# A change to a kernel

A Trainium2 kernel in raw Bass. Each change is traced through the code before it is run; then its result is given, and at the end why.

## The inputs

From the reference program:

~~~python
kernel_name = 'mk_adj_resnorm_d2_adj_r2_5a2d00'
~~~

The reference program's inputs, by name, type and shape:

~~~text
x: float32 [32, 256, 512]
adj: float32 [256, 256]
L0_gnn_wq: float32 [256]
L0_gnn_wk: float32 [256]
L0_gnn_bm: float32 [256]
L1_gnn_W_lang: float32 [512, 512]
L1_gnn_W_grav: float32 [512, 512]
L1_gnn_W_V: float32 [512, 512]
L1_gnn_W_O: float32 [512, 512]
L1_gnn_gate_logit: float32 []
L1_gnn_log_sigma: float32 []
~~~

## The kernel

This version passes the check below. Parts that the changes do not touch are left out, as marked.

~~~python
from contextlib import ExitStack
import concourse.bass as bass
from concourse import mybir
F32 = mybir.dt.float32
F16 = mybir.dt.float16
ALU = mybir.AluOpType
ACT = mybir.ActivationFunctionType
AX = mybir.AxisListType
RMAX = bass.bass_isa.ReduceOp.max
P = 128
LN_EPS = 1e-5
DEG_EPS = 1e-8
NORM_EPS2 = 1e-16
SLOPE = 0.01
TOP = 4.0
LN256 = 5.545177444479562
# ... lines 17 to 26 stand in the diff
    x_v = x.rearrange("(t j) (c p) n -> t p j c n", j=2, p=P)
    out_v = out.rearrange("(t j) (c p) n -> t j p c n", j=2, p=P)
    with ExitStack() as ctx:
        def sb(name, shape, dt=F32):
            return ctx.enter_context(nc.sbuf_tensor(name, [P, *shape], dt))
        def sem(name):
            return ctx.enter_context(nc.semaphore(name))
        ident = sb("ident", [P])
        ones = sb("ones", [P])
        ident16, ones16 = sb("ident16", [P], F16), sb("ones16", [P], F16)
        neg16 = sb("neg16", [P], F16)
        mask = sb("mask", [OC, O])
# ... lines 39 to 46 stand in the diff
        qk_raw = sb("qk_raw", [CC, 2])
        knobs = sb("knobs", [2])
# ... lines 49 to 54 stand in the diff
        tiny = sb("tiny", [8])
        eps = sb("eps", [4])
        turn_q, turn_y, turn_o = sb("turn_q", [2]), sb("turn_y", [1]), sb("turn_o", [1])
        x_in = sb("x_in", [2, CC, N])
        x_res = sb("x_res", [2, CC, N])
        x_hi, x_lo = sb("x_hi", [2, CC, N], F16), sb("x_lo", [2, CC, N], F16)
        xw_hi, xw_lo = sb("xw_hi", [2, NC, OW], F16), sb("xw_lo", [2, NC, OW], F16)
# ... lines 62 to 77 left out
        ht_hi, ht_lo = sb("ht_hi", [DC, 2 * O], F16), sb("ht_lo", [DC, 2 * O], F16)
        z_hi, z_lo = sb("z_hi", [2 * DC, 2 * O], F16), sb("z_lo", [2 * DC, 2 * O], F16)
# ... lines 80 to 82 left out
        sq_g, sq_ghi, sq_glo = sb("sq_g", [4]), sb("sq_ghi", [4], F16), sb("sq_glo", [4], F16)
        diag_ghi, diag_glo = sb("diag_ghi", [2, O], F16), sb("diag_glo", [2, O], F16)
        diag_r = sb("diag_r", [4, P])
        a_l, a_g = sb("a_l", [2, OC, O]), sb("a_g", [2, OC, O])
# ... lines 87 to 89 left out
        o = sb("o", [2 * OC, N])
        o_stat, o_mv = sb("o_stat", [2 * OC, 6]), sb("o_mv", [2 * OC, 2])
        o_var, o_rstd = sb("o_var", [2 * OC]), sb("o_rstd", [2 * OC])
        wl_raw = agg_t[:].rearrange("p j c n -> p (j c n)").rearrange("p (c n) -> p c n", c=DC)
        wg_raw, wv_raw, wo_raw = y[:], o[:], h[:]
# ... lines 95 to 109 stand in the diff
        s = {n: sem(n) for n in names}
        block = ctx.enter_context(nc.Block())
# ... lines 112 to 120 left out
        def _(sp):
            sp.dma_start(adjT_raw, adjT.rearrange("(c p) o -> p c o", p=P)).then_inc(s["small_loaded"], 16)
            sp.dma_start(qk_raw[:], wqk).then_inc(s["small_loaded"], 16)
            sp.dma_start(bias_m[:], bm).then_inc(s["small_loaded"], 16)
            sp.dma_start(knobs[:, 0:1], gate).then_inc(s["small_loaded"], 16)
            sp.dma_start(knobs[:, 1:2], sigma).then_inc(s["small_loaded"], 16)
# ... lines 127 to 133 stand in the diff
                    wait(sp, s["x_lo_done"], 2 * r)
# ... lines 135 to 142 stand in the diff
                if l1:
                    for j in range(2):
                        sp.wait_ge(s["normed"], 2 * p + j + 1)
                        sp.dma_start(out_v[p, j], o[:, 2 * j:2 * j + 2, :]).then_inc(s["stored"], 16)
            pipeline(sp, step)
            sp.wait_ge(s["stored"], 32 * PAIRS)
        @block.tensor
        def _(pe):
            def product(dst, parts, skip=False, first=True):
                n = len(parts)
                for i, (ah, al, bh, bl) in enumerate(parts):
                    pe.matmul(dst, ah, bh, start=(i == 0 and first), stop=False, skip_group_check=skip)
# ... lines 155 to 167 stand in the diff
                q, r = p + 1, p + 2
                def k_rows():
                    pe.wait_ge(s["dk_done"], q + 1)
                    for j, b in ((0, 7), (1, 4)):
                        pe.wait_ge(s["xw_lo_done"], 8 * q + 8)
                        n = slice(j * NC, (j + 1) * NC)
                        pe.matmul(bank[b][:], ones16[:], dk_hi[:, n, :].rearrange("p a n -> p (a n)"),
                                  start=True, stop=False)
                        pe.matmul(bank[b][:], ones16[:], dk_lo[:, n, :].rearrange("p a n -> p (a n)"),
# ... lines 177 to 198 stand in the diff
                            if l0:
                                pe.wait_ge(s["t_done"], 2 * q + 2)
# ... lines 201 to 214 stand in the diff
                        rows = slice(k * P, (k + 1) * P)
                        pe_last = product(bank[k][:], [(ht_hi[:, d, rows], ht_lo[:, d, rows],
# ... lines 217 to 223 stand in the diff
                            pe.matmul(halves[6 + j][:, c, :], neg16[:], diag_ghi[:, j, :],
                                      start=False, stop=False, skip_group_check=True)
# ... lines 226 to 232 stand in the diff
                    pe.matmul(bank[0][:], ones[:], diag_r[:].rearrange("p a n -> p (a n)"),
                              start=True, stop=True).then_inc(s["r_mm"], 1)
                if l0:
                    for k in range(8):
                        j, m = k // NC, slice((k % NC) * P, (k % NC + 1) * P)
                        b = (1, 2, 3, 0)[k % 4]
                        pe.wait_ge(s["att_lo_done"], 8 * q + 4 * j + 4)
                        if k == 0:
                            pe.wait_ge(s["xw_lo_done"], 8 * q + 8)
                        if k < 3:
                            wait(pe, s["v_lo_done"], 4 * p + k + 2)
                        elif k == 3:
                            wait(pe, s["mr_done"], 2 * p + 2)
# ... lines 246 to 265 left out
                if l1:
                    for k in range(4):
                        j, c = k // 2, slice((k % 2) * P, (k % 2 + 1) * P)
                        pe.wait_ge(s["kt_lo_done"], 2 * p + j + 1)
                        if k == 0:
                            pe.wait_ge(s["v_lo_done"], 4 * p + 4)
# ... lines 272 to 300 stand in the diff
        @block.scalar
        def _(act):
            def split_setup0():
                act.wait_ge(s["scales0"], 1)
                act.activation(wm_hi[:, :, 0:O], adjT_raw, ACT.Copy, scale=scale[:, 0:1]).then_inc(s["wm_hi_done"], 1)
# ... lines 306 to 318 stand in the diff
                def vb_tile(g):
                    j, n = g // NC, g % NC
                    act.wait_ge(s["ab_done"], 2 * q + j + 1)
                    act.wait_ge(s["uv_done"], q + 1)
                    wait(act, s["att_done"], 8 * q + g - 1)
                    act.activation(vb[:, g % 2, :], b_row[:, j, :], ACT.Copy, scale=v_col[:, j, n:n + 1])\
                       .then_inc(s["vb_done"], 1)
                def att_hi_tile(g):
                    wait(act, s["ot_mm"], 8 * q)
# ... lines 328 to 336 left out
                for g in range(8 + 3):
                    if l1 and g < 8:
                        act.wait_ge(s["z_mm"], 8 * p + g + 1)
                        act.activation(z_hi[:, g, :], bank[g % 4][:], ACT.Copy).then_inc(s["z_hi_done"], 1)
                    if l0 and g == 1:
                        ab_rows()
                    if l0 and 2 <= g < 10:
# ... lines 344 to 350 stand in the diff
                    for j in range(2):
                        act.wait_ge(s["clamp_done"], 2 * p + j + 1)
                        act.activation(a_g[:, j], a_g[:, j], ACT.Exp, scale=c_grav[:, 0:1]).then_inc(s["exp_done"], 1)
                if l0:
                    for k in range(8):
                        act.wait_ge(s["den_done"], 8 * q + k + 1)
                        act.activation(agg_t[:, k // NC, k % NC, :], bank[(1, 2, 3, 0)[k % 4]][:, 0:O], ACT.Copy,
                                       scale=den_inv[:, k:k + 1]).then_inc(s["agg_done"], 1)
                        if k >= 4 and isinstance(p, int) and p == -1:
                            wvo_hi_tile(k - 4)
                if l1:
                    for j in range(2):
                        act.wait_ge(s["kt_mm"], 2 * p + j + 1)
                        act.activation(kt_hi[:, j], halves[4 + j], ACT.Copy).then_inc(s["kt_hi_done"], 1)
                if l0:
                    wait(act, s["h_done"], 4 * q)
                    for k in range(4):
# ... lines 368 to 390 stand in the diff
            pipeline(act, step)
        @block.vector
        def _(dve):
            def scales(cols, ready, done, count):
                lo, hi = cols
                dve.wait_ge(ready, 1)
                dve.tensor_scalar(unscale[:, lo:hi], top_all[:, lo:hi], 1e-30, 1.0 / TOP, ALU.max, ALU.mult)\
                   .then_inc(s["setup_a"], 1)
                dve.wait_ge(s["setup_a"], count)
                dve.reciprocal(scale[:, lo:hi], unscale[:, lo:hi]).then_inc(done, 1)
# ... lines 401 to 407 stand in the diff
                dve.memset(xw_lo[:, :, :, O:OW], 0.0).then_inc(s["consts_set"], 1)
                dve.memset(shift[:], LN256).then_inc(s["consts_set"], 1)
                dve.wait_ge(s["small_loaded"], 80)
                dve.tensor_reduce(top_part[:, 0:1], adjT_raw, AX.XY, ALU.max, apply_absolute_value=True)
                dve.tensor_reduce(top_part[:, 1:2], qk_raw[:], AX.XY, ALU.max, apply_absolute_value=True)\
                   .then_inc(s["top0"], 1)
                dve.wait_ge(s["consts_set"], 7)
                scales((0, 2), s["top0_all"], s["scales0"], 1)
                dve.wait_ge(s["wm_hi_done"], 1)
                dve.wait_ge(s["scales0"], 1)
                dve.scalar_tensor_tensor(out=wm_lo[:, :, 0:O], in0=adjT_raw, scalar=scale[:, 0:1], in1=wm_hi[:, :, 0:O],
                                         op0=ALU.mult, op1=ALU.subtract).then_inc(s["wm_lo_done"], 1)
                dve.wait_ge(s["wqk_hi_done"], 1)
                dve.scalar_tensor_tensor(out=wm_lo[:, :, O:OW], in0=qk_raw[:], scalar=scale[:, 1:2], in1=wm_hi[:, :, O:OW],
                                         op0=ALU.mult, op1=ALU.subtract).then_inc(s["wqk_lo_done"], 1)
                dve.tensor_scalar(c_u[:], unscale[:, 1:2], 1.0, None, ALU.mult)
# ... lines 424 to 453 stand in the diff
                dve.wait_ge(s["sig_a"], 1)
                dve.tensor_scalar(tiny[:, 6:7], tiny[:, 0:1], 1.0, None, ALU.add).then_inc(s["sig_d"], 1)
                dve.wait_ge(s["sig_d"], 5)
                dve.reciprocal(tiny[:, 7:8], tiny[:, 6:7]).then_inc(s["sig_d"], 1)
                dve.wait_ge(s["sig_d"], 6)
# ... lines 459 to 468 stand in the diff
                dve.wait_ge(s["mask_cut"], 1)
            def step(p, l1, l0, new):
                q, r = p + 1, p + 2
                def den(k):
                    dve.wait_ge(s["ot_mm"], 8 * q + k + 1)
                    wait(dve, s["agg_done"], 8 * p + k + 1)
# ... lines 475 to 480 left out
                def xw_lo_tile(k):
                    dve.wait_ge(s["xw_hi_done"], 8 * r + k + 1)
                    dve.tensor_copy(qk[:, k, :], bank[late[k % 4]][:, O:OW])
                    dve.tensor_tensor(xw_lo[:, k // NC, k % NC, 0:O], bank[late[k % 4]][:, 0:O],
                                      xw_hi[:, k // NC, k % NC, 0:O], ALU.subtract).then_inc(s["xw_lo_done"], 1)
# ... lines 486 to 491 left out
                def att_tile(g):
                    j, n = g // NC, g % NC
                    dve.wait_ge(s["vb_done"], 8 * q + g + 1)
                    wait(dve, s["att_lo_done"], 8 * q + g - 1)
# ... lines 496 to 498 left out
                for g in range(8 + 2):
                    if l1 and g < 8:
                        dve.wait_ge(s["z_hi_done"], 8 * p + g + 1)
                        dve.tensor_tensor(z_lo[:, g, :], bank[g % 4][:], z_hi[:, g, :], ALU.subtract)\
                           .then_inc(s["z_lo_done"], 1)
                    if l0 and g == 1:
# ... lines 505 to 510 stand in the diff
                    for j in range(2):
                        dve.tensor_copy(x_hi[:, j], x_in[:, j]).then_inc(s["x_hi_done"], 1)
                if l1:
                    for k in range(4):
                        j, c = k // 2, k % 2
                        dve.wait_ge(s["s_mm"], 4 * p + j + 1)
# ... lines 517 to 519 left out
                    last.then_inc(s["sq_l_done"], 1)
                    dve.wait_ge(s["sq_l_done"], p + 1)
                    dve.tensor_scalar(sq_lc[:], sq_l[:], c_norm[:, 0:1], None, ALU.max).then_inc(s["sq_lc_done"], 1)
                    for k in range(4):
                        j, c = k // 2, k % 2
                        dve.wait_ge(s["s_mm"], 4 * p + 3 + j)
                        block_ = halves[6 + j][:, c, c * P:(c + 1) * P]
                        last = dve.scalar_tensor_tensor(out=diag_junk[:, 4 + k, :], in0=block_, scalar=0.5,
                                                        in1=ident[:], op0=ALU.mult, op1=ALU.mult,
# ... lines 529 to 537 stand in the diff
                        dve.tensor_scalar(diag_ghi[:, k // 2, rows], ident16[:], sq_ghi[:, k:k + 1], None, ALU.mult)
                    dve.wait_ge(s["sq_glo_done"], p + 1)
                    for k in range(4):
                        rows = slice((k % 2) * P, (k % 2 + 1) * P)
                        last = dve.tensor_scalar(diag_glo[:, k // 2, rows], ident16[:], sq_glo[:, k:k + 1], None,
                                                 ALU.mult)
                        if k % 2 == 1:
                            last.then_inc(s["diag_g_done"], 1)
                    dve.wait_ge(s["r_l_done"], p + 1)
                    for k in range(4):
                        last = dve.tensor_scalar(diag_r[:, k, :], ident[:], r_l[:, k:k + 1], None, ALU.mult)
                    last.then_inc(s["diag_r_done"], 1)
# ... lines 550 to 626 left out
                elif l0:
                    for k in range(8):
                        den(k)
                        split_wvo(k)
# ... lines 631 to 645 stand in the diff
                    dve.tensor_scalar(turn_y[:], y_stat[:, 3, 0:1], 1.0, None, ALU.mult)
                    for k in range(4):
                        last = dve.bn_aggr(y_mv[:, k, :], y_stat[:, k, :])
                    last.then_inc(s["y_mv_done"], 1)
                if l1:
                    wait(dve, s["stored"], 32 * p)
                    for k in range(4):
                        dve.wait_ge(s["o_mm"], 4 * p + k + 1)
                        dve.scalar_tensor_tensor(out=o[:, k, :], in0=bank[late[k]][:], scalar=c_out[:, 0:1],
                                                 in1=h[:, k, :], op0=ALU.mult, op1=ALU.add).then_inc(s["o_done"], 1)
                if l0:
                    dve.wait_ge(s["y_rstd_done"], q + 1)
                    dve.wait_ge(s["y_mv_done"], q + 1)
                    wait(dve, s["o_done"], 4 * q)
# ... lines 660 to 676 stand in the diff
                    dve.tensor_copy(k_hi[:], qk[:, :, 1]).then_inc(s["k_hi_done"], 1)
                    dve.wait_ge(s["k_hi_done"], r + 1)
                    dve.tensor_tensor(k_lo[:], qk[:, :, 1], k_hi[:], ALU.subtract).then_inc(s["k_lo_done"], 1)
                    for n in range(2 * NC):
                        dve.tensor_scalar(dk_hi[:, n, :], ident16[:], k_hi[:, n:n + 1], None, ALU.mult)
                    dve.wait_ge(s["k_lo_done"], r + 1)
                    for n in range(2 * NC):
                        last = dve.tensor_scalar(dk_lo[:, n, :], ident16[:], k_lo[:, n:n + 1], None, ALU.mult)
                    last.then_inc(s["dk_done"], 1)
                    dve.wait_ge(s["q_max_done"], r + 1)
                    wait(dve, s["uv_done"], r)
                    for j in range(2):
# ... lines 689 to 695 stand in the diff
                        dve.wait_ge(s["o_done"], 4 * p + k + 1)
                        dve.bn_stats(o_stat[:, k, :], o[:, k, :]).then_inc(s["o_stat_done"], 1)
                    dve.wait_ge(s["o_stat_done"], 4 * p + 4)
                    dve.tensor_scalar(turn_o[:], o_stat[:, 3, 0:1], 1.0, None, ALU.mult)
# ... lines 700 to 712 left out
        def _(pool):
# ... lines 714 to 720 left out
            def largest(cols, ready, done):
                pool.wait_ge(ready, 1)
                pool.partition_all_reduce(top_all[:, cols[0]:cols[1]], top_part[:, cols[0]:cols[1]], P, RMAX)\
                    .then_inc(done, 1)
            def cut_mask():
                pool.wait_ge(s["mask_loaded"], 16)
                pool.affine_select(out=mask[:], in_=mask[:], compare_op=ALU.not_equal, fill=0.0, base=0,
                                   pattern=[[P, OC], [-1, O]], channel_multiplier=1).then_inc(s["mask_cut"], 1)
            def step(p, l1, l0, new):
                q, r = p + 1, p + 2
                if l0:
                    wait(pool, s["ot_mm"], 8 * q)
                    for g in range(8):
                        pool.wait_ge(s["att_hi_done"], 8 * q + g + 1)
# ... lines 735 to 740 stand in the diff
                    pool.tensor_tensor(r_l[:], sq_lc[:], exponent[:], ALU.pow).then_inc(s["r_l_done"], 1)
                if new:
                    if isinstance(p, int) and p == -1:
                        largest((4, 5), s["topv"], s["topv_all"])
                    wait(pool, s["wx_mm"], 8 * r)
                    for j in range(2):
                        pool.wait_ge(s["x_hi_done"], 2 * r + j + 1)
# ... lines 748 to 765 stand in the diff
                    pool.tensor_tensor(o_var[:], o_mv[:, :, 1], eps[:], ALU.add).then_inc(s["o_var_done"], 1)
                    pool.wait_ge(s["o_var_done"], p + 1)
                    wait(pool, s["normed"], 2 * p)
# ... lines 769 to 772 left out
def kernel(**inputs):
# ... lines 774 to 777 left out
    laid = {
        "x": a["x"],
        "adj": a["adj"],
# ... lines 781 to 788 stand in the diff
        "sigma": np.broadcast_to(a["L1_gnn_log_sigma"].reshape(1, 1), (P, 1)),
    }
# ... lines 791 to 800 left out
~~~

## The check

Each version is built for the chip and then run in the instruction-level simulator with its race detector on. The run must end, and the outputs must be finite and agree with the reference within bounds. A version can fail by a data race, a semaphore race, a deadlock, NaN or inf, wrong values, a read of memory that it has not written, or a refusal by the build. The simulator fills memory that was never written with NaN and refuses most reads of bytes that still belong to an earlier tile.

## Change 1, to the kernel above

~~~diff
--- before.py
+++ after.py
@@ -17,10 +17,10 @@
 def wait(engine, semaphore, count):
     if not (isinstance(count, int) and count <= 0):
         engine.wait_ge(semaphore, count)
-def build(nc, x, adj, adjT, wqk, bm, wlT, wgT, wv, woT, gate, sigma, out):
+def build(nc, x, adj, adjT, wqk, bm, wl, wg, wv, woT, gate, sigma, out):
     B, C, N = x.shape
     O = adj.shape[0]
-    D = wlT.shape[0]
+    D = wl.shape[0]
     PAIRS = B // 2
     CC, OC, NC, DC = C // P, O // P, N // P, D // P
     assert C == O == 2 * P and N == D == 4 * P
@@ -39,8 +39,8 @@
         exponent = sb("exponent", [4])
         shift = sb("shift", [1])
         bias_m = sb("bias_m", [OC])
-        wl_hi, wl_lo = sb("wl_hi", [DC, D], F16), sb("wl_lo", [DC, D], F16)
-        wg_hi, wg_lo = sb("wg_hi", [DC, D], F16), sb("wg_lo", [DC, D], F16)
+        ul_hi, ul_lo = sb("ul_hi", [DC, D], F16), sb("ul_lo", [DC, D], F16)
+        ug_hi, ug_lo = sb("ug_hi", [DC, D], F16), sb("ug_lo", [DC, D], F16)
         wvo_hi, wvo_lo = sb("wvo_hi", [DC, D], F16), sb("wvo_lo", [DC, D], F16)
         OW = O + 2
         wm_hi, wm_lo = sb("wm_hi", [CC, OW], F16), sb("wm_lo", [CC, OW], F16)
@@ -49,6 +49,8 @@
         top_part, top_all = sb("top_part", [8]), sb("top_all", [8])
         scale = sb("scale", [8])
         unscale = sb("unscale", [8])
+        half_scale = sb("half_scale", [2])
+        top_gram = sb("top_gram", [2, 3])
         c_u, c_v, c_a, c_b = (sb(n, [1]) for n in ("c_u", "c_v", "c_a", "c_b"))
         c_grav, c_wl, c_wg, c_out = (sb(n, [1]) for n in ("c_grav", "c_wl", "c_wg", "c_out"))
         c_norm = sb("c_norm", [4])
@@ -95,15 +97,18 @@
         adjT_raw = att[:].rearrange("p a n -> p (a n)")[:, 0:CC * O].rearrange("p (c n) -> p c n", c=CC)
         bank = [ctx.enter_context(nc.psum_tensor(f"bank{i}", [P, 512], F32)) for i in range(8)]
         halves = [b[:].rearrange("p (c n) -> p c n", c=2) for b in bank]
+        wvo_bank = (7, 4, 5, 6)
+        gram_rows = (((0, 0, 0), (1, 1, 0), (3, 1, 3 * P), (2, 2, 0)),
+                     ((0, 3, 0), (1, 6, 0), (3, 6, 3 * P), (2, 2, 2 * P)))
         late = (6, 7, 4, 5)
         names = """x_loaded xr_loaded small_loaded wl_loaded wg_loaded wv_loaded wo_loaded mask_loaded stored
-            consts_set mask_cut top0 top0_all top1 top1_all topv topv_all scales0 scales1 scalev setup_a
-            setup_d setup_p wm_hi_done wqk_hi_done wl_hi_done wvo_hi_done wm_lo_done wqk_lo_done wl_lo_done
+            consts_set mask_cut top0 top0_all top_l top_l_all top_g top_g_all topv topv_all scales0 scales_l scales_g scalev half_l half_g gram_mm gram_part u_hi_done u_lo_done setup_a
+            setup_d setup_p wm_hi_done wqk_hi_done wvo_hi_done wm_lo_done wqk_lo_done
             wvo_lo_done wvo_mm sig_a sig_d
             x_hi_done x_lo_done wx_mm xw_hi_done xw_lo_done k_mm k_hi_done k_lo_done dk_done q_part_done q_max_done q_rel_done uv_done
             t_done ab_done vb_done att_done att_hi_done att_lo_done ot_mm den_done agg_done to_mm relu_done
-            y_done y_stat_done y_mv_done y_var_done y_rstd_done h_done ht_mm ht_hi_done ht_lo_done
-            z_mm z_hi_done z_lo_done s_mm sq_l_done sq_lc_done r_l_done sq_g_done sq_ghi_done sq_glo_done diag_g_done diag_r_done g_mm clamp_done
+            y_done y_odd_done y_stat_done y_mv_done y_var_done y_rstd_done h_done ht_mm ht_hi_done ht_lo_done
+            z_mm z_hi_done z_lo_done t_mm tcopy_done s_mm sq_l_done sq_lc_done r_l_done sq_g_done sq_ghi_done sq_glo_done diag_g_done diag_r_done g_mm clamp_done
             exp_done v_mm v_hi_done v_lo_done r_mm mr_done al_done dl_done sl_done ag_done dgr_done sg_done
             kl_done k_done kt_mm kt_hi_done kt_lo_done o_mm o_done o_stat_done o_mv_done o_var_done o_rstd_done
             normed""".split()
@@ -127,7 +132,8 @@
             def step(p, l1, l0, new):
                 q, r = p + 1, p + 2
                 if l0:
-                    wait(sp, s["y_done"], 4 * q)
+                    wait(sp, s["y_done"], 2 * q)
+                    wait(sp, s["y_odd_done"], 2 * q)
                     wait(sp, s["x_loaded"], 16 * (q + 1))
                     sp.dma_start(x_res[:], x_in[:]).then_inc(s["xr_loaded"], 16)
                 if new:
@@ -135,8 +141,8 @@
                     wait(sp, s["xr_loaded"], 16 * r)
                     sp.dma_start(x_in[:], x_v[r]).then_inc(s["x_loaded"], 16)
                 if isinstance(p, int) and p == -2:
-                    sp.dma_start(wl_raw, wlT.rearrange("(c p) e -> p c e", p=P)).then_inc(s["wl_loaded"], 16)
-                    sp.dma_start(wg_raw, wgT.rearrange("(c p) e -> p c e", p=P)).then_inc(s["wg_loaded"], 16)
+                    sp.dma_start(wl_raw, wl.rearrange("(c p) d -> p c d", p=P)).then_inc(s["wl_loaded"], 16)
+                    sp.dma_start(wg_raw, wg.rearrange("(c p) d -> p c d", p=P)).then_inc(s["wg_loaded"], 16)
                     sp.dma_start(wv_raw, wv.rearrange("(c p) d -> p c d", p=P)).then_inc(s["wv_loaded"], 16)
                     sp.dma_start(wo_raw, woT.rearrange("(c p) e -> p c e", p=P)).then_inc(s["wo_loaded"], 16)
                     sp.dma_start(mask[:], adj.rearrange("(c p) m -> p c m", p=P)).then_inc(s["mask_loaded"], 16)
@@ -155,13 +161,27 @@
                     pe.matmul(dst, ah, bl, start=False, stop=False, skip_group_check=skip)
                     last = pe.matmul(dst, al, bh, start=False, stop=(i == n - 1), skip_group_check=skip)
                 return last
+            def gram(kind):
+                raw = (wl_raw, wg_raw)[kind]
+                pe.wait_ge(s[("wl_loaded", "wg_loaded")[kind]], 16)
+                for i, (d, b, col) in enumerate(gram_rows[kind]):
+                    width = D - d * P
+                    if kind == 1 and i == 1:
+                        pe.wait_ge(s["xw_lo_done"], 8)
+                    for f in range(DC):
+                        last = pe.matmul(bank[b][:, col:col + width], raw[:, f, d * P:(d + 1) * P],
+                                         raw[:, f, d * P:D], start=(f == 0 and (col == 0)),
+                                         stop=(f == DC - 1), skip_group_check=True)
+                last.then_inc(s["gram_mm"], 1)
             def fuse_weights():
                 pe.wait_ge(s["wv_loaded"], 16)
                 pe.wait_ge(s["wo_loaded"], 16)
                 pe.wait_ge(s["t_done"], 2)
                 for d in range(DC):
+                    if d == DC - 1:
+                        pe.wait_ge(s["u_lo_done"], 2)
                     for f in range(DC):
-                        last = pe.matmul(bank[late[d]][:], wv_raw[:, f, d * P:(d + 1) * P], wo_raw[:, f, :],
+                        last = pe.matmul(bank[wvo_bank[d]][:], wv_raw[:, f, d * P:(d + 1) * P], wo_raw[:, f, :],
                                          start=(f == 0), stop=(f == DC - 1))
                     last.then_inc(s["wvo_mm"], 1)
             def step(p, l1, l0, new):
@@ -177,22 +197,22 @@
                                   start=False, stop=True).then_inc(s["k_mm"], 1)
                 if l0 and not l1:
                     k_rows()
+                    gram(1)
                     fuse_weights()
                 if l1:
                     for g in range(8):
-                        hi, lo = (wl_hi, wl_lo) if g < 4 else (wg_hi, wg_lo)
-                        e = slice((g % 4) * P, (g % 4 + 1) * P)
+                        hi, lo = (ul_hi, ul_lo) if g < 4 else (ug_hi, ug_lo)
+                        block_e = DC - 1 - g % 4
+                        e = slice(block_e * P, (block_e + 1) * P)
                         if g == 0:
-                            if isinstance(p, int) and p == 0:
-                                pe.wait_ge(s["wl_lo_done"], 2)
                             pe.wait_ge(s["ht_lo_done"], 4 * p + 4)
                         if g >= 4:
                             pe.wait_ge(s["z_lo_done"], 8 * p + g - 3)
                         product(bank[g % 4][:], [(hi[:, d, e], lo[:, d, e], ht_hi[:, d, :], ht_lo[:, d, :])
-                                                 for d in range(DC)]).then_inc(s["z_mm"], 1)
+                                                 for d in range(block_e + 1)]).then_inc(s["z_mm"], 1)
                         if g == 1 and l0:
                             k_rows()
-                    for k in range(4):
+                    def t_product(k):
                         kind, j = k // 2, k % 2
                         pe.wait_ge(s["z_lo_done"], 8 * p + 4 * kind + 4)
                         if k == 0:
@@ -201,14 +221,30 @@
                                 pe.wait_ge(s["xw_lo_done"], 8 * q + 8)
                             else:
                                 pe.wait_ge(s["o_done"], 4 * p)
+                        cols = slice(j * O, (j + 1) * O)
                         for c in range(OC):
                             rows = slice(j * O + c * P, j * O + (c + 1) * P)
-                            cols = slice(j * O, (j + 1) * O)
                             last = product(halves[4 + k][:, c, :],
                                            [(z_hi[:, 4 * kind + e, rows], z_lo[:, 4 * kind + e, rows],
-                                             z_hi[:, 4 * kind + e, cols], z_lo[:, 4 * kind + e, cols])
+                                             ht_hi[:, e, cols], ht_lo[:, e, cols])
                                             for e in range(DC)], skip=True, first=(c == 0))
+                        last.then_inc(s["t_mm"], 1)
+                    def add_transposed(k):
+                        kind, j = k // 2, k % 2
+                        t_copy = (a_l, a_g)[kind]
+                        pe.wait_ge(s["tcopy_done"], 4 * p + k + 1)
+                        for c in range(OC):
+                            for m in range(OC):
+                                last = pe.matmul(halves[4 + k][:, c, m * P:(m + 1) * P],
+                                                 t_copy[:, j, m, c * P:(c + 1) * P], ident[:],
+                                                 start=False, stop=True, skip_group_check=True)
                         last.then_inc(s["s_mm"], 1)
+                    t_product(0)
+                    t_product(1)
+                    t_product(2)
+                    add_transposed(0)
+                    add_transposed(1)
+                    t_product(3)
                     if isinstance(p, int) and p == 0:
                         pe.wait_ge(s["wvo_lo_done"], 4)
                     def v_product(k):
@@ -217,7 +253,10 @@
                                                         wvo_hi[:, d, :], wvo_lo[:, d, :]) for d in range(DC)])
                         pe_last.then_inc(s["v_mm"], 1)
                     v_product(0)
+                    add_transposed(2)
+                    add_transposed(3)
                     v_product(1)
+                    v_product(2)
                     for j in range(2):
                         pe.wait_ge(s["diag_g_done"], 2 * p + j + 1)
                         for c in range(OC):
@@ -226,7 +265,6 @@
                             last = pe.matmul(halves[6 + j][:, c, :], neg16[:], diag_glo[:, j, :],
                                              start=False, stop=True, skip_group_check=True)
                         last.then_inc(s["g_mm"], 1)
-                    v_product(2)
                     v_product(3)
                     pe.wait_ge(s["diag_r_done"], p + 1)
                     pe.wait_ge(s["v_lo_done"], 4 * p + 1)
@@ -272,29 +310,36 @@
                         product(bank[late[k]][:], [(kt_hi[:, j, m, c], kt_lo[:, j, m, c],
                                                       v_hi[:, 2 * j + m, :], v_lo[:, 2 * j + m, :])
                                                      for m in range(OC)]).then_inc(s["o_mm"], 1)
+                def wx_product(k):
+                    j, n = k // NC, slice((k % NC) * P, (k % NC + 1) * P)
+                    if isinstance(p, int) and p == -1 and k < 4:
+                        pe.wait_ge(s["wvo_lo_done"], 4)
+                    if k % 4 == 0:
+                        pe.wait_ge(s["x_lo_done"], 2 * r + j + 1)
+                    if k < 4:
+                        wait(pe, s["o_done"], 4 * p + k + 1)
+                    else:
+                        pe.wait_ge(s["xw_lo_done"], 8 * r + k - 3)
+                    product(bank[late[k % 4]][:, 0:OW],
+                            [(x_hi[:, j, c, n], x_lo[:, j, c, n], wm_hi[:, c, :], wm_lo[:, c, :])
+                             for c in range(CC)]).then_inc(s["wx_mm"], 1)
                 if new:
                     if isinstance(p, int) and p == -2:
                         pe.wait_ge(s["wm_lo_done"], 1)
                         pe.wait_ge(s["wqk_lo_done"], 1)
-                    for k in range(8):
-                        j, n = k // NC, slice((k % NC) * P, (k % NC + 1) * P)
-                        if isinstance(p, int) and p == -1 and k < 4:
-                            pe.wait_ge(s["wvo_lo_done"], k + 1)
-                        if k % 4 == 0:
-                            pe.wait_ge(s["x_lo_done"], 2 * r + j + 1)
-                        if k < 4:
-                            wait(pe, s["o_done"], 4 * p + k + 1)
-                        else:
-                            pe.wait_ge(s["xw_lo_done"], 8 * r + k - 3)
-                        product(bank[late[k % 4]][:, 0:OW],
-                                [(x_hi[:, j, c, n], x_lo[:, j, c, n], wm_hi[:, c, :], wm_lo[:, c, :])
-                                 for c in range(CC)]).then_inc(s["wx_mm"], 1)
+                    for k in range(4):
+                        wx_product(k)
                 if l0:
                     pe.wait_ge(s["h_done"], 4 * q + 4)
                     for d in range(DC):
                         for k in range(4):
                             last = pe.transpose(bank[d][:, k * P:(k + 1) * P], h[:, k, d * P:(d + 1) * P], ident[:])
                         last.then_inc(s["ht_mm"], 1)
+                if new:
+                    for k in range(4, 8):
+                        wx_product(k)
+                if isinstance(p, int) and p == -2:
+                    gram(0)
             pe.wait_ge(s["consts_set"], 7)
             pe.wait_ge(s["setup_p"], 5)
             pipeline(pe, step)
@@ -306,13 +351,19 @@
                 act.activation(wm_hi[:, :, O:OW], qk_raw[:], ACT.Copy, scale=scale[:, 1:2]).then_inc(s["wqk_hi_done"], 1)
                 act.activation(tiny[:, 0:1], knobs[:, 0:1], ACT.Exp, scale=-1.0)
                 act.activation(tiny[:, 1:2], knobs[:, 1:2], ACT.Exp, scale=-2.0).then_inc(s["sig_a"], 1)
-            def split_setup1():
-                act.wait_ge(s["scales1"], 1)
-                act.activation(wl_hi[:], wl_raw, ACT.Copy, scale=scale[:, 2:3]).then_inc(s["wl_hi_done"], 1)
-                act.activation(wg_hi[:], wg_raw, ACT.Copy, scale=scale[:, 3:4]).then_inc(s["wl_hi_done"], 1)
+            def u_hi(kind):
+                act.wait_ge(s[("half_l", "half_g")[kind]], 1)
+                hi = (ul_hi, ug_hi)[kind]
+                for d, b, col in gram_rows[kind]:
+                    last = act.activation(hi[:, d, d * P:(d + 1) * P], bank[b][:, col:col + P], ACT.Copy,
+                                          scale=half_scale[:, kind:kind + 1])
+                    if d < DC - 1:
+                        last = act.activation(hi[:, d, (d + 1) * P:D], bank[b][:, col + P:col + D - d * P], ACT.Copy,
+                                              scale=scale[:, 2 + kind:3 + kind])
+                last.then_inc(s["u_hi_done"], 1)
             def wvo_hi_tile(d):
                 act.wait_ge(s["scalev"], 1)
-                act.activation(wvo_hi[:, d, :], bank[late[d]][:], ACT.Copy, scale=scale[:, 4:5])\
+                act.activation(wvo_hi[:, d, :], bank[wvo_bank[d]][:], ACT.Copy, scale=scale[:, 4:5])\
                    .then_inc(s["wvo_hi_done"], 1)
             def step(p, l1, l0, new):
                 q, r = p + 1, p + 2
@@ -344,7 +395,13 @@
                         vb_tile(g - 2)
                     if l0 and g >= 3:
                         att_hi_tile(g - 3)
-                if l1:
+                    if isinstance(p, int) and p == -1 and g == 5:
+                        u_hi(1)
+                if l1:
+                    for k in range(4):
+                        act.wait_ge(s["t_mm"], 4 * p + k + 1)
+                        act.activation((a_l, a_g)[k // 2][:, k % 2], halves[4 + k], ACT.Copy)\
+                           .then_inc(s["tcopy_done"], 1)
                     for k in range(4):
                         act.wait_ge(s["v_mm"], 4 * p + k + 1)
                         act.activation(v_hi[:, k, :], bank[k][:], ACT.Copy).then_inc(s["v_hi_done"], 1)
@@ -368,23 +425,28 @@
                         act.wait_ge(s["to_mm"], 4 * q + k + 1)
                         act.activation(y[:, k, :], bank[(k + 1) % 4][:], ACT.Relu, bias=bias_m[:, k % 2:k % 2 + 1],
                                        scale=unscale[:, 0:1]).then_inc(s["relu_done"], 1)
-                if new:
-                    for k in range(8):
-                        act.wait_ge(s["wx_mm"], 8 * r + k + 1)
-                        act.activation(xw_hi[:, k // NC, k % NC, 0:O], bank[late[k % 4]][:, 0:O], ACT.Copy)\
-                           .then_inc(s["xw_hi_done"], 1)
-                if isinstance(p, int) and p == -2:
-                    split_setup1()
+                def xw_hi_tile(k):
+                    act.wait_ge(s["wx_mm"], 8 * r + k + 1)
+                    act.activation(xw_hi[:, k // NC, k % NC, 0:O], bank[late[k % 4]][:, 0:O], ACT.Copy)\
+                       .then_inc(s["xw_hi_done"], 1)
+                if new:
+                    for k in range(4):
+                        xw_hi_tile(k)
                 if l0:
                     for d in range(DC):
                         act.wait_ge(s["ht_mm"], 4 * q + d + 1)
                         act.activation(ht_hi[:, d, :], bank[d][:], ACT.Copy).then_inc(s["ht_hi_done"], 1)
+                if new:
+                    for k in range(4, 8):
+                        xw_hi_tile(k)
                 if new:
                     act.wait_ge(s["q_rel_done"], r + 1)
                     wait(act, s["att_done"], 8 * r)
                     wait(act, s["vb_done"], 8 * r)
                     act.activation(u_col[:], q_rel[:], ACT.Exp, scale=c_u[:, 0:1])
                     act.activation(v_col[:], q_rel[:], ACT.Exp, scale=c_v[:, 0:1]).then_inc(s["uv_done"], 1)
+                if isinstance(p, int) and p == -2:
+                    u_hi(0)
             split_setup0()
             act.wait_ge(s["setup_d"], 1)
             act.wait_ge(s["consts_set"], 7)
@@ -401,7 +463,7 @@
             def setup0():
                 dve.memset(ones[:], 1.0).then_inc(s["consts_set"], 1)
                 dve.memset(ones16[:], 1.0).then_inc(s["consts_set"], 1)
-                dve.memset(neg16[:], -32768.0).then_inc(s["consts_set"], 1)
+                dve.memset(neg16[:], -16.0).then_inc(s["consts_set"], 1)
                 dve.wait_ge(s["setup_p"], 5)
                 dve.tensor_copy(ident16[:], ident[:]).then_inc(s["consts_set"], 1)
                 dve.memset(xw_hi[:, :, :, O:OW], 1.0).then_inc(s["consts_set"], 1)
@@ -424,30 +486,48 @@
                 dve.tensor_scalar(c_v[:], unscale[:, 1:2], SLOPE, None, ALU.mult)
                 dve.tensor_scalar(c_a[:], unscale[:, 1:2], 1.0 - SLOPE, None, ALU.mult)
                 dve.tensor_scalar(c_b[:], unscale[:, 1:2], SLOPE - 1.0, None, ALU.mult).then_inc(s["setup_d"], 1)
-            def scales_w():
-                dve.wait_ge(s["wl_loaded"], 16)
-                dve.tensor_reduce(top_part[:, 2:3], wl_raw, AX.XY, ALU.max, apply_absolute_value=True)
-                dve.wait_ge(s["wg_loaded"], 16)
-                dve.tensor_reduce(top_part[:, 3:4], wg_raw, AX.XY, ALU.max, apply_absolute_value=True)\
-                   .then_inc(s["top1"], 1)
-                scales((2, 4), s["top1_all"], s["scales1"], 2)
-            def split_w():
-                for i, (lo, hi, raw) in enumerate(((wl_lo, wl_hi, wl_raw), (wg_lo, wg_hi, wg_raw))):
-                    dve.wait_ge(s["wl_hi_done"], i + 1)
-                    dve.scalar_tensor_tensor(out=lo[:], in0=raw, scalar=scale[:, 2 + i:3 + i], in1=hi[:],
-                                             op0=ALU.mult, op1=ALU.subtract).then_inc(s["wl_lo_done"], 1)
+            def gram_top(kind):
+                dve.wait_ge(s["gram_mm"], kind + 1)
+                for i, (b, lo, hi) in enumerate((((0, 0, D), (1, 0, D), (2, 0, 2 * P)),
+                                                 ((3, 0, D), (6, 0, D), (2, 2 * P, D)))[kind]):
+                    last = dve.tensor_reduce(top_gram[:, kind, i:i + 1], bank[b][:, lo:hi], AX.X, ALU.max,
+                                             apply_absolute_value=True)
+                last.then_inc(s["gram_part"], 1)
+                dve.wait_ge(s["gram_part"], kind + 1)
+                dve.tensor_reduce(top_part[:, 2 + kind:3 + kind], top_gram[:, kind, :], AX.X, ALU.max)\
+                   .then_inc(s[("top_l", "top_g")[kind]], 1)
+            def gram_scales(kind):
+                ready, done, half = (("top_l_all", "scales_l", "half_l"), ("top_g_all", "scales_g", "half_g"))[kind]
+                scales((2 + kind, 3 + kind), s[ready], s[done], 2 + kind)
+                dve.wait_ge(s[done], 1)
+                dve.tensor_scalar(half_scale[:, kind:kind + 1], scale[:, 2 + kind:3 + kind], 0.5, None, ALU.mult)\
+                   .then_inc(s[half], 1)
+            def u_lo(kind):
+                dve.wait_ge(s["u_hi_done"], kind + 1)
+                dve.wait_ge(s[("half_l", "half_g")[kind]], 1)
+                hi, lo = ((ul_hi, ul_lo), (ug_hi, ug_lo))[kind]
+                for d, b, col in gram_rows[kind]:
+                    own, rest = slice(d * P, (d + 1) * P), slice((d + 1) * P, D)
+                    last = dve.scalar_tensor_tensor(out=lo[:, d, own], in0=bank[b][:, col:col + P],
+                                                    scalar=half_scale[:, kind:kind + 1], in1=hi[:, d, own],
+                                                    op0=ALU.mult, op1=ALU.subtract)
+                    if d < DC - 1:
+                        last = dve.scalar_tensor_tensor(out=lo[:, d, rest], in0=bank[b][:, col + P:col + D - d * P],
+                                                        scalar=scale[:, 2 + kind:3 + kind], in1=hi[:, d, rest],
+                                                        op0=ALU.mult, op1=ALU.subtract)
+                last.then_inc(s["u_lo_done"], 1)
             def split_wvo(k):
                 if k < 4:
                     dve.wait_ge(s["wvo_mm"], k + 1)
-                    dve.tensor_reduce(tiny[:, 2 + k:3 + k], bank[late[k]][:], AX.X, ALU.max,
+                    dve.tensor_reduce(tiny[:, 2 + k:3 + k], bank[wvo_bank[k]][:], AX.X, ALU.max,
                                       apply_absolute_value=True).then_inc(s["sig_d"], 1)
                 elif k == 4:
                     dve.wait_ge(s["sig_d"], 4)
                     dve.tensor_reduce(top_part[:, 4:5], tiny[:, 2:2 + DC], AX.X, ALU.max).then_inc(s["topv"], 1)
-                    scales((4, 5), s["topv_all"], s["scalev"], 3)
+                    scales((4, 5), s["topv_all"], s["scalev"], 4)
                 for d in {5: (0,), 6: (1,), 7: (2, 3)}.get(k, ()):
                     dve.wait_ge(s["wvo_hi_done"], d + 1)
-                    dve.scalar_tensor_tensor(out=wvo_lo[:, d, :], in0=bank[late[d]][:], scalar=scale[:, 4:5],
+                    dve.scalar_tensor_tensor(out=wvo_lo[:, d, :], in0=bank[wvo_bank[d]][:], scalar=scale[:, 4:5],
                                              in1=wvo_hi[:, d, :], op0=ALU.mult, op1=ALU.subtract)\
                        .then_inc(s["wvo_lo_done"], 1)
             def constants():
@@ -459,10 +539,8 @@
                 dve.tensor_scalar(c_wl[:], tiny[:, 7:8], 256.0, None, ALU.mult)
                 dve.tensor_scalar(c_wg[:], tiny[:, 7:8], -256.0, 256.0, ALU.mult, ALU.add)
                 dve.tensor_scalar(c_out[:], unscale[:, 4:5], 1.0 / 256.0, None, ALU.mult)
-                dve.scalar_tensor_tensor(out=c_grav[:], in0=unscale[:, 3:4], scalar=unscale[:, 3:4],
-                                         in1=tiny[:, 1:2], op0=ALU.mult, op1=ALU.mult)
-                dve.scalar_tensor_tensor(out=tiny[:, 6:7], in0=scale[:, 2:3], scalar=NORM_EPS2,
-                                         in1=scale[:, 2:3], op0=ALU.mult, op1=ALU.mult).then_inc(s["setup_d"], 1)
+                dve.tensor_scalar(c_grav[:], tiny[:, 1:2], unscale[:, 3:4], None, ALU.mult)
+                dve.tensor_scalar(tiny[:, 6:7], scale[:, 2:3], NORM_EPS2, None, ALU.mult).then_inc(s["setup_d"], 1)
                 dve.wait_ge(s["setup_d"], 2)
                 dve.tensor_scalar(c_norm[:], ones[:, 0:4], tiny[:, 6:7], None, ALU.mult).then_inc(s["setup_d"], 1)
                 dve.wait_ge(s["setup_d"], 3)
@@ -505,6 +583,13 @@
                         t_rows()
                     if l0 and g >= 2:
                         att_tile(g - 2)
+                    if isinstance(p, int) and p == -1:
+                        if g == 4:
+                            gram_top(1)
+                        if g == 5:
+                            gram_scales(1)
+                        if g == 7:
+                            u_lo(1)
                 if new:
                     dve.wait_ge(s["x_loaded"], 16 * (r + 1))
                     wait(dve, s["wx_mm"], 8 * r)
@@ -529,9 +614,9 @@
                                                         accum_out=sq_g[:, k:k + 1])
                     last.then_inc(s["sq_g_done"], 1)
                     dve.wait_ge(s["sq_g_done"], p + 1)
-                    dve.tensor_scalar(sq_ghi[:], sq_g[:], 2.0 ** -15, None, ALU.mult).then_inc(s["sq_ghi_done"], 1)
+                    dve.tensor_scalar(sq_ghi[:], sq_g[:], 2.0 ** -4, None, ALU.mult).then_inc(s["sq_ghi_done"], 1)
                     dve.wait_ge(s["sq_ghi_done"], p + 1)
-                    dve.scalar_tensor_tensor(out=sq_glo[:], in0=sq_g[:], scalar=2.0 ** -15, in1=sq_ghi[:],
+                    dve.scalar_tensor_tensor(out=sq_glo[:], in0=sq_g[:], scalar=2.0 ** -4, in1=sq_ghi[:],
                                              op0=ALU.mult, op1=ALU.subtract).then_inc(s["sq_glo_done"], 1)
                     for k in range(4):
                         rows = slice((k % 2) * P, (k % 2 + 1) * P)
@@ -631,15 +716,20 @@
                     constants()
                 if l0:
                     def y_stat_tile(k):
-                        dve.wait_ge(s["y_done"], 4 * q + k + 1)
+                        if k % 2:
+                            dve.wait_ge(s["y_odd_done"], 2 * q + k // 2 + 1)
+                        else:
+                            dve.wait_ge(s["y_done"], 2 * q + k // 2 + 1)
                         dve.bn_stats(y_stat[:, k, :], y[:, k, :]).then_inc(s["y_stat_done"], 1)
                     dve.wait_ge(s["xr_loaded"], 16 * (q + 1))
-                    for k in range(4):
+                    for k in (0, 2):
                         dve.wait_ge(s["relu_done"], 4 * q + k + 1)
                         dve.tensor_tensor(y[:, k, :], y[:, k, :], x_res[:, k // 2, k % 2, :], ALU.add)\
                            .then_inc(s["y_done"], 1)
-                        if k >= 1:
-                            y_stat_tile(k - 1)
+                        if k == 0:
+                            y_stat_tile(0)
+                    y_stat_tile(1)
+                    y_stat_tile(2)
                     y_stat_tile(3)
                     wait(dve, s["y_rstd_done"], q)
                     dve.wait_ge(s["y_stat_done"], 4 * q + 4)
@@ -660,17 +750,18 @@
                     for k in range(4):
                         dve.tensor_scalar(h[:, k, :], y[:, k, :], y_mv[:, k, 0:1], y_rstd[:, k:k + 1],
                                           ALU.subtract, ALU.mult).then_inc(s["h_done"], 1)
-                if isinstance(p, int) and p == -2:
-                    scales_w()
                 if new:
                     wait(dve, s["uv_done"], r)
-                    for k in range(8):
+                    for k in range(4):
                         xw_lo_tile(k)
                 if l0:
                     for d in range(DC):
                         dve.wait_ge(s["ht_hi_done"], 4 * q + d + 1)
                         dve.tensor_tensor(ht_lo[:, d, :], bank[d][:], ht_hi[:, d, :], ALU.subtract)\
                            .then_inc(s["ht_lo_done"], 1)
+                if new:
+                    for k in range(4, 8):
+                        xw_lo_tile(k)
                 if new:
                     dve.wait_ge(s["xw_lo_done"], 8 * r + 8)
                     dve.tensor_reduce(q_part[:], q_cols, AX.X, ALU.max).then_inc(s["q_part_done"], 1)
@@ -689,7 +780,9 @@
                         last = dve.tensor_scalar(q_rel[:, j, :], q_cols[:, j, :], q_max[:, j:j + 1], None, ALU.subtract)
                     last.then_inc(s["q_rel_done"], 1)
                     if isinstance(p, int) and p == -2:
-                        split_w()
+                        gram_top(0)
+                        gram_scales(0)
+                        u_lo(0)
                 if l1:
                     wait(dve, s["o_rstd_done"], p)
                     for k in range(4):
@@ -735,6 +828,8 @@
                         n = (g // NC, g % NC)
                         pool.tensor_tensor(att_lo[:, n[0], n[1], :], att[:, g % 2, :], att_hi[:, n[0], n[1], :],
                                            ALU.subtract).then_inc(s["att_lo_done"], 1)
+                        if isinstance(p, int) and p == -1 and g == 1:
+                            largest((3, 4), s["top_g"], s["top_g_all"])
                 if l1:
                     pool.wait_ge(s["sq_lc_done"], p + 1)
                     wait(pool, s["sl_done"], p)
@@ -748,18 +843,22 @@
                         pool.tensor_tensor(x_lo[:, j], x_in[:, j], x_hi[:, j], ALU.subtract)\
                             .then_inc(s["x_lo_done"], 1)
                 if l0:
+                    pool.wait_ge(s["xr_loaded"], 16 * (q + 1))
+                    for k in (1, 3):
+                        pool.wait_ge(s["relu_done"], 4 * q + k + 1)
+                        pool.tensor_tensor(y[:, k, :], y[:, k, :], x_res[:, k // 2, k % 2, :], ALU.add)\
+                            .then_inc(s["y_odd_done"], 1)
                     pool.wait_ge(s["y_mv_done"], q + 1)
                     pool.tensor_tensor(y_var[:], y_mv[:, :, 1], eps[:], ALU.add).then_inc(s["y_var_done"], 1)
                     pool.wait_ge(s["y_var_done"], q + 1)
                     wait(pool, s["h_done"], 4 * q)
                     pool.tensor_tensor(y_rstd[:], y_var[:], exponent[:], ALU.pow).then_inc(s["y_rstd_done"], 1)
-                if isinstance(p, int) and p == -2:
-                    largest((2, 4), s["top1"], s["top1_all"])
                 if new:
                     pool.wait_ge(s["q_part_done"], r + 1)
                     pool.tensor_tensor(turn_q[:], q_part[:], q_part[:], ALU.add)
                     pool.partition_all_reduce(q_max[:], q_part[:], P, RMAX).then_inc(s["q_max_done"], 1)
                 if isinstance(p, int) and p == -2:
+                    largest((2, 3), s["top_l"], s["top_l_all"])
                     cut_mask()
                 if l1:
                     pool.wait_ge(s["o_mv_done"], p + 1)
@@ -781,8 +880,8 @@
         "adjT": a["adj"].T,
         "wqk": np.stack([a["L0_gnn_wq"], a["L0_gnn_wk"]], -1).reshape(2, P, 2).transpose(1, 0, 2),
         "bm": a["L0_gnn_bm"].reshape(2, P).T,
-        "wlT": a["L1_gnn_W_lang"].T,
-        "wgT": a["L1_gnn_W_grav"].T,
+        "wl": a["L1_gnn_W_lang"],
+        "wg": a["L1_gnn_W_grav"],
         "wv": a["L1_gnn_W_V"],
         "woT": a["L1_gnn_W_O"].T,
         "gate": np.broadcast_to(a["L1_gnn_gate_logit"].reshape(1, 1), (P, 1)),
~~~

### Trace

1. Hunks in order.
   - `build` takes `wl`/`wg` untransposed. `wl_hi..wg_lo` become `ul_hi..ug_lo`, same shape.
   - New `half_scale`, `top_gram`. New `wvo_bank = (7,4,5,6)` and `gram_rows`. Semaphore names change, and `y_odd_done` is added.
   - SP waits on two y counters and loads `wl`, `wg` by rows.
   - PE gains `gram`, and `fuse_weights` moves banks. The z loop uses `block_e = DC - 1 - g % 4`. S is now T plus its transpose (`t_product`, `add_transposed`). The v order moves, and wx is split around the h transposes.
   - ACT gains `u_hi` and the `tcopy` copies into `a_l`/`a_g`. xw_hi is split.
   - DVE: `neg16` is -16. `gram_top`, `gram_scales`, `u_lo` are added, constants change, y adds are halved, xw_lo is split.
   - Pool: the `largest` call for columns 2:4 is split into two calls, and odd y adds are added.
   - Host arrays are renamed.

2. Gram algebra. `raw[:, f, d*P:(d+1)*P]` against `raw[:, f, d*P:D]`, summed over f, gives row block d of M = W^T W from column block d onward. `u_hi` and `u_lo` scale the diagonal block by `half_scale` and the rest by `scale`. So U is block upper with half diagonal blocks, and U + U^T = M times the scale. The diagonal block of M is symmetric, so a full half-block is right. S = T + T^T with T = h^T U h holds.

3. Accumulation flags in gram. Kind 0: d=0 fills bank 0 (512 columns), d=1 bank 1 (384), d=3 bank 1 columns 384:512 without start, d=2 bank 2 columns 0:256. Does d=3 add to stale data? The start of d=1 cleared the bits of all of bank 1, and only columns 0:384 were set, so it overwrites. Kind 1, d=2, writes bank 2 columns 256:512 without start. The last start in bank 2 was kind 0's, which cleared all and set only 0:256. `k_rows` in between uses banks 7 and 4. It overwrites too.

4. Are bank 2 reads of kind 0 ordered against kind 1's write? At p=-1 PE runs `k_rows` (waits `dk_done` 1, `xw_lo_done` 8), then `gram(1)` (waits `wg_loaded` 16 and `xw_lo_done` 8). DVE increments `dk_done` before `gram_top(0)` and `u_lo(0)`, and ACT reads bank 2 in `u_hi(0)`. No printed PE wait on `u_lo_done` stands before the d=2 write; the wait for 2 comes only in `fuse_weights`. The columns are disjoint (0:256 against 256:512), so no byte is shared. The Trainium skill's PSUM page says two engines collide in one bank and quadrant even at disjoint columns if they access it in the same cycle. This is a possible collision, dependent on timing; it stays open.

5. Other bank reuse. `fuse_weights` d=3 goes to bank 6, which held gram(1), and waits `u_lo_done` 2. The ot products in banks 1, 2, 3, 0 follow on PE behind that same wait. wx at p=-1 waits `wvo_lo_done` 4 before banks 6, 7, 4, 5. These are ordered.

6. Deadlock, p=-1. DVE g=4 does att_tile(2), then `gram_top(1)` waits `gram_mm` 2, which PE reaches without needing att. Pool after g=1 waits `top_g`; it needed `att_hi_done` 2, from ACT at g=4, from DVE att_tile(1). DVE g=5 `gram_scales(1)` needs `top_g_all`, and ACT `u_hi(1)` at g=5 needs `half_g`. ACT has already issued vb_tile(3) for DVE's att_tile(3). At g=6 vb_tile(4) follows `u_hi(1)`, and DVE has set `half_g` by then. `setup_a` counts run 1, 2, 3, 4, matching the calls. No cycle.

7. wx split. PE does wx 0..3, transposes, wx 4..7. ACT does xw_hi 0..3, ht_hi, xw_hi 4..7, and DVE follows the same order. wx 4 waits `xw_lo_done` 8r+1, met before ht_lo. Consistent.

8. Odd y tiles on Pool: SBUF operands only, waiting on `relu_done` and `xr_loaded`. SP waits both counters at 2q before reloading `x_res`. `y_stat_tile(1)` waits `y_odd_done` 2q+1. Closed.

9. Scaling and T copies. `neg16` -16 with `2.0 ** -4` still multiplies to -1. `c_grav` now uses one `unscale`, as M is scaled once. In `add_transposed` the stationary operand is T[m rows, c columns] against `ident`, giving T^T in block (c, m). `tcopy_done` 4p+k+1 orders it behind the ACT copy. No fault in that addition.

10. The z loop. PE at g=0 has block_e = 3, e = 384:512, sum d = 0..3, into bank 0. At g=1 it is block 2, at g=2 block 1, at g=3 block 0 (sum d=0 only). For each block, d ≤ block_e matches upper U, and no unwritten part of U is read. Where does the block land? ACT is unaltered: `act.activation(z_hi[:, g, :], bank[g % 4][:], ACT.Copy)`, and DVE: `z_lo[:, g, :]`. So `z[:, 0]` holds block 3, `z[:, 1]` block 2, `z[:, 2]` block 1, `z[:, 3]` block 0; for kind 1, slot 4 holds block 3 and slot 7 block 0.

11. The reader. `t_product` pairs `z_hi[:, 4 * kind + e, rows]` with `ht_hi[:, e, cols]`. For e=0 that is z block 3 with h block 0; for e=1, z block 2 with h block 1; for e=3, z block 0 with h block 3. Could ht be stored reversed? The transposes put `h[:, k, d*P:(d+1)*P]` in `bank[d]` and `ht_hi[:, d, :]`, and the z product itself pairs `hi[:, d, e]` with `ht_hi[:, d, :]`. So ht is in natural order. The old code contracted z with z, where slot order did not matter; now it does.

12. Consequence. T becomes the sum over e of z_{3-e}^T h_e, not h^T U h, for both kinds, both batches and every pair. The diagonals feeding `sq_l` and `sq_g` are no longer squared norms. They can be negative, and `sq_lc` then clamps to `c_norm`, keeping the power finite but very large. The language and gravity matrices both come out wrong and enter the output through kt and o.

13. Weighing. The misordered contraction is certain on every schedule and leaves numbers finite by the clamps. The bank 2 overlap of step 4 shares no bytes and depends on timing, so it ranks second. The forecast is a run that ends with outputs outside the bounds, with a bank conflict report as the alternative.

Verdict before the run: it gives wrong values (chance of passing: 4 in 100).

### Result

The version failed with a data race.

~~~text
PsumBankConflict: PSUM bank conflict (core 0): PE WRITE(bank2) and the earlier DVE READ(bank2) both use PSUM bank 2, partitions 0-31, and nothing orders them: the earlier instruction is DVE instruction #59 and engine PE is only synchronized with DVE instructions through #54.
Prior Instruction I-3089 : DVE TensorReduce out=[dt.float32@top_gram_set+2:[[6, 128], [1, 1]]] in=[dt.float32@bank2_set:[[512, 128], [1, 256]]] op=AluOpType.max axis=AxisListType.X apply_absolute_value=True  update:S[gram_part]++1
Current Instruction I-236 :  PE Matmult out=[dt.float32@bank2_set+256:[[512, 128], [1, 256]]] in=[dt.float32@y_set+256:[[2048, 128], [1, 256]], dt.float32@y_set+256:[[2048, 128], [1, 128]]] start_tensor_calc=False stop_tensor_calc=False tile_size=(128, 128) tile_position=(0, 0) 
~~~

## Trying a fix

Step 4 found it: I-3089, DVE #59, is `gram_top(0)` reading bank 2; I-236 is `gram(1)` writing columns 256:512, synchronized only through #54. PE must wait for `u_lo_done` 1, bank 2's last kind 0 reader. Steps 10 and 11 name a second fault, the reversed z slots, mended too.

~~~diff
--- before.py
+++ after.py
@@ -167,4 +167,6 @@
                 for i, (d, b, col) in enumerate(gram_rows[kind]):
                     width = D - d * P
+                    if kind == 1 and i == 3:
+                        pe.wait_ge(s["u_lo_done"], 1)
                     if kind == 1 and i == 1:
                         pe.wait_ge(s["xw_lo_done"], 8)
@@ -227,5 +229,5 @@
                             last = product(halves[4 + k][:, c, :],
                                            [(z_hi[:, 4 * kind + e, rows], z_lo[:, 4 * kind + e, rows],
-                                             ht_hi[:, e, cols], ht_lo[:, e, cols])
+                                             ht_hi[:, DC - 1 - e, cols], ht_lo[:, DC - 1 - e, cols])
                                             for e in range(DC)], skip=True, first=(c == 0))
                         last.then_inc(s["t_mm"], 1)
~~~

`u_lo(0)` follows `gram_top(0)` on DVE and waits for `u_hi(0)`, so count 1 orders every kind 0 reader before the bank 2 write. It needs only `gram_mm` 1, already issued by PE, so no cycle is expected. Pairing slot e with h block `DC - 1 - e` restores T for both kinds. The remaining risk is another bank conflict in left-out lines or the tolerance; a pass is more likely. Chance of passing: 83 in 100.

The patched version passed the check.

The run confirms that the two edits together pass; neither was tested alone, and the patched version was not run on a chip. The wait cures the missing order, since `u_lo(0)` itself reads bank 2 last. It gives up the overlap of that write with the kind 0 split. The forecast's "It needs only `gram_mm` 1" is false: count 1 also needs Pool's `top_l_all` and ACT's `u_hi_done` 1.

## Why change 1 failed

The Trainium skill's PSUM page gives the rule: two engines may not access one bank and quadrant at the same time, even at disjoint columns, so a wait has to order them. Before the change no product of `wl` or `wg` with itself stood in PSUM; both weights were split from SBUF.

The second rule is that a contraction must pair equal blocks. The old code paired z with z, so slot order cancelled.

On a chip an overlap in time would raise `PSUM_COLLISION` and can corrupt the reads; whether the two meet there is not run.

The trace in hindsight. Step 4 found the place and the missing wait on `u_lo_done`. It then called the race "a possible collision, dependent on timing", and step 13 ranked it second because the accesses share no bytes.

The assumption left unchecked was that the detector needs an actual overlap. The message shows that a missing order is enough, and it comes before any output is compared.

Steps 10 and 11 hold as a reading of the code, and the patched version mends that pairing too. The wrong values that it would give, and step 12's claim that they stay finite, were not run, since no version had the wait without the new pairing. Step 3's overwrite reasoning holds.

To carry over. When a change puts two matmul groups into different columns of one PSUM bank and quadrant, look for a wait that orders the second group's writes behind every other engine's accesses to the first, unless those accesses themselves wait for the second group's writes. Disjoint columns do not excuse its absence, and this check reports the missing order itself.
